# A change to a kernel

A Trainium2 kernel in Tile for eight cores. Each change is traced through the code before it is run; then its result is given, and at the end why.

## The inputs

From the reference program:

~~~python
kernel_name = 'mk_adj_resnorm_d2_adj_r2_983db1'
~~~

The reference program's inputs, by name, type and shape, before any split over the cores:

~~~text
x: bfloat16 [4096, 64]
adj: bfloat16 [4096, 4096]
L0_gnn_relationship_features: bfloat16 [4096, 64]
L0_gnn_W_obj: bfloat16 [64, 64]
L0_gnn_b_obj: bfloat16 [64]
L0_gnn_W_nobj: bfloat16 [64, 64]
L0_gnn_b_nobj: bfloat16 [64]
L0_gnn_W_rel: bfloat16 [64, 64]
L0_gnn_b_rel: bfloat16 [64]
L0_gnn_W_skip: bfloat16 [64, 64]
L0_gnn_b_skip: bfloat16 [64]
L0_gnn_Wa_w: bfloat16 [128, 1]
L0_gnn_Wa_b: bfloat16 [1]
L1_gnn_weight: bfloat16 [64, 64]
L1_gnn_bias: bfloat16 [64]
~~~

## The kernel

This version passes the check below.

~~~python
import concourse.bass as bass
from concourse import mybir
from concourse.masks import make_identity
BF = mybir.dt.bfloat16
F32 = mybir.dt.float32
I16 = mybir.dt.int16
ALU = mybir.AluOpType
AF = mybir.ActivationFunctionType
N, D, NC = 4096, 64, 8
OWN = N // NC
NB = N // 128
MAXN = 100
EPS = 1e-5
WSCALE = float(2 ** 27)
GROUPS = [list(range(NC))]
MESH = ("core_a", "core_b", "hbm")
def input_shard_spec():
    return {"x": (MESH, None), "adj": (MESH, None), "L0_gnn_relationship_features": (MESH, None)}
def kernel(tc, ins, outs):
    nc = tc.nc
    adj, x, r = ins["adj"], ins["x"], ins["L0_gnn_relationship_features"]
    out = outs[0]
    with tc.sbuf_pool(name="sb", bufs=1) as sb, tc.psum_pool(name="ps", bufs=1) as ps, \
            tc.sbuf_pool(name="cb", bufs=4) as cpool:
        xr = sb.tile([128, 4, 2 * D], BF, name="xr")
        nc.sync.dma_start(out=xr[:, :, :D], in_=x[:, :].rearrange("(p t) d -> p t d", p=128))
        rowv = adj[:, :].rearrange("(p t) j -> p t j", t=4)
        rowt = {}
        for c in (3, 2, 1, 0):
            rowt[c] = sb.tile([128, 4, 1024], BF, name=f"row{c}")
            nc.sync.dma_start(out=rowt[c][:], in_=rowv[:, :, c * 1024:(c + 1) * 1024])
        wnb = sb.tile([D, D], BF, name="wnb")
        wcat = sb.tile([128, D], BF, name="wcat")
        wobj = sb.tile([D, D], BF, name="wobj")
        w1 = sb.tile([D, D], BF, name="w1")
        bnb = sb.tile([1, D], BF, name="bnb")
        b3 = sb.tile([3, D], BF, name="b3")
        bias1 = sb.tile([1, D], BF, name="bias1")
        row1 = lambda n: ins[n][:].rearrange("(a d) -> a d", a=1)
        nc.scalar.dma_start(out=wnb[:], in_=ins["L0_gnn_W_nobj"][:, :])
        nc.scalar.dma_start(out=bnb[:], in_=row1("L0_gnn_b_nobj"))
        nc.scalar.dma_start(out=xr[:, :, D:], in_=r[:, :].rearrange("(p t) d -> p t d", p=128))
        nc.scalar.dma_start(out=wcat[:D, :], in_=ins["L0_gnn_W_skip"][:, :])
        nc.scalar.dma_start(out=wcat[D:, :], in_=ins["L0_gnn_W_rel"][:, :])
        nc.scalar.dma_start(out=wobj[:], in_=ins["L0_gnn_W_obj"][:, :])
        for i, n in enumerate(("skip", "obj", "rel")):
            nc.gpsimd.dma_start(out=b3[i:i + 1, :], in_=row1("L0_gnn_b_" + n))
        nc.gpsimd.dma_start(out=w1[:], in_=ins["L1_gnn_weight"][:, :])
        nc.gpsimd.dma_start(out=bias1[:], in_=row1("L1_gnn_bias"))
        ident = sb.tile([128, 128], BF, name="ident")
        make_identity(nc, ident[:])
        tmat = sb.tile([128, 128], BF, name="tmat")
        qmat = sb.tile([128, 128], BF, name="qmat")
        nc.gpsimd.memset(tmat[:], -128.0)
        nc.gpsimd.affine_select(out=tmat[:], in_=tmat[:], pattern=[[-1, 128]], compare_op=ALU.is_ge,
                                fill=0.0, base=0, channel_multiplier=1)
        nc.gpsimd.affine_select(out=tmat[:], in_=tmat[:], pattern=[[-1, 128]], compare_op=ALU.not_equal,
                                fill=128.0 * MAXN, base=0, channel_multiplier=1)
        nc.vector.tensor_scalar(qmat[:], tmat[:], -1.0, -128.0, op0=ALU.mult, op1=ALU.add)
        ones = sb.tile([3, 128], BF, name="ones")
        nc.vector.memset(ones[:], 1.0)
        epst = sb.tile([128, 1], F32, name="epst")
        nc.vector.memset(epst[:], EPS)
        warm = sb.tile([128, 1], F32, name="warm")
        nc.scalar.activation(warm[:], epst[:], AF.Sqrt)
        xT_p = ps.tile([D, 4, 128], BF, name="pt", bufs=2)
        for t in range(4):
            nc.tensor.transpose(xT_p[:, t, :], xr[:, t, :D], ident[:])
        xT = sb.tile([D, 4, 128], BF, name="xT")
        nc.vector.tensor_copy(xT[:], xT_p[:])
        z_p = ps.tile([128, 4, D], F32, name="acc", bufs=2)
        for t in range(4):
            nc.tensor.matmul(z_p[:, t, :], lhsT=xT[:, t, :], rhs=wnb[:], start=True, stop=False)
            nc.tensor.matmul(z_p[:, t, :], lhsT=ones[:1, :], rhs=bnb[:], start=False, stop=True)
        z = sb.tile([128, 4, D], BF, name="z")
        nc.vector.tensor_copy(z[:], z_p[:])
        psend = sb.tile([128, NC, 4, D], BF, name="psend")
        wT = sb.tile([128, NB, OWN], BF, name="wT")
        cprev = [None]
        def l0_chunk(c):
            g = ps.tile([128, 2, 4, D], F32, name="acc", bufs=2)
            for h in range(2):
                for tj in range(4):
                    for tl in range(4):
                        lhs = rowt[c][:, tl, h * 512:(h + 1) * 512].rearrange("l (p t) -> l t p", t=4)[:, tj, :]
                        nc.tensor.matmul(g[:, h, tj, :], lhsT=lhs, rhs=z[:, tl, :], start=(tl == 0), stop=(tl == 3))
            nc.vector.tensor_copy(psend[:, 2 * c:2 * c + 2, :, :], g[:])
        def row_block(b):
            src = rowt[b // 8]
            j0 = (b % 8) * 128
            pt = ps.tile([128, 512], BF, name="pt", bufs=2)
            for t in range(4):
                nc.tensor.transpose(pt[:, t * 128:(t + 1) * 128], src[:, t, j0:j0 + 128], ident[:])
            c = cpool.tile([128, 512], BF, name="c")
            v = ps.tile([128, 512], F32, name="v", bufs=3)
            if cprev[0] is None:
                nc.vector.tensor_scalar(c[:], pt[:], 0.0, None, op0=ALU.not_equal)
                nc.tensor.matmul(v[:], lhsT=tmat[:], rhs=c[:], start=True, stop=True)
            else:
                nc.vector.scalar_tensor_tensor(out=c[:], in0=pt[:], scalar=0.0, in1=cprev[0][:],
                                               op0=ALU.not_equal, op1=ALU.add)
                nc.tensor.matmul(v[:], lhsT=qmat[:], rhs=cprev[0][:], start=True, stop=False)
                nc.tensor.matmul(v[:], lhsT=tmat[:], rhs=c[:], start=False, stop=True)
            nc.scalar.activation(wT[:, b, :].bitcast(I16), v[:], AF.Relu)
            cprev[0] = c
        def layernorm(src, dst_f32, dst_bf, nm):
            st = sb.tile([128, 4, 6], F32, name="st" + nm)
            mv = sb.tile([128, 4, 2], F32, name="mv" + nm)
            sd = sb.tile([128, 4], F32, name="sd" + nm)
            for t in range(4):
                nc.vector.bn_stats(out=st[:, t, :], in_=src[:, t, :])
            for t in range(4):
                nc.vector.bn_aggr(out=mv[:, t, :], in_=st[:, t, :])
            nc.scalar.activation(sd[:], mv[:, :, 1], AF.Sqrt, bias=epst[:])
            nc.vector.reciprocal(sd[:], sd[:])
            for t in range(4):
                nc.vector.tensor_scalar(dst_bf[:, t, :], src[:, t, :], mv[:, t, 0:1], sd[:, t:t + 1],
                                        op0=ALU.subtract, op1=ALU.mult)
            if dst_f32 is not None:
                for t in range(4):
                    nc.gpsimd.tensor_scalar(dst_f32[:, t, :], src[:, t, :], mv[:, t, 0:1], sd[:, t:t + 1],
                                            op0=ALU.subtract, op1=ALU.mult)
        with tc.high_priority() if hasattr(tc, "high_priority") else tc.named_scope("l0"):
            for c in (3, 2, 1, 0):
                l0_chunk(c)
            precv = sb.tile([128, NC, 4, D], BF, name="precv")
            with tc.collective(replica_groups=GROUPS, shared_outs=[precv[:]], sems=1, stream="a") as cc:
                (recv,) = cc.sems
                inc = cc.remote_dma_broadcast_einops(precv[:], psend[:], remote_sem=recv, rearrange="R p S t f -> S p R t f")
                cc.wait_inc(recv, inc, acquire=[precv[:]])
            xrT_p = ps.tile([128, 4, 128], BF, name="pt", bufs=2)
            for t in range(4):
                nc.tensor.transpose(xrT_p[:, t, :], xr[:, t, :], ident[:])
            xrT = sb.tile([128, 4, 128], BF, name="xrT")
            nc.vector.tensor_copy(xrT[:], xrT_p[:])
            y = ps.tile([128, 4, D], F32, name="acc", bufs=2)
            for t in range(4):
                nc.tensor.matmul(y[:, t, :], lhsT=xrT[:, t, :], rhs=wcat[:], start=(t == 0), stop=False, skip_group_check=True)
                nc.tensor.matmul(y[:, t, :], lhsT=xrT[:D, t, :], rhs=wobj[:], start=False, stop=False, skip_group_check=True)
                nc.tensor.matmul(y[:, t, :], lhsT=xrT[:D, t, :], rhs=ident[:D, :D], start=False, stop=False, skip_group_check=True)
                nc.tensor.matmul(y[:, t, :], lhsT=ones[:], rhs=b3[:], start=False, stop=False, skip_group_check=True)
            yf = y[:].rearrange("p t d -> p (t d)")
            for c in range(NC):
                nc.tensor.matmul(yf, lhsT=ident[:], rhs=precv[:, c, :, :].rearrange("p t d -> p (t d)"),
                                 start=False, stop=(c == NC - 1), skip_group_check=True)
            ys = sb.tile([128, 4, D], F32, name="ys")
            nc.vector.tensor_copy(ys[:], y[:])
            x1 = sb.tile([128, 4, D], F32, name="x1")
            x1b = sb.tile([128, 4, D], BF, name="x1b")
            layernorm(ys, x1, x1b, "a")
            x1T_p = ps.tile([D, 4, 128], BF, name="pt", bufs=2)
            for t in range(4):
                nc.tensor.transpose(x1T_p[:, t, :], x1b[:, t, :], ident[:])
            x1T = sb.tile([D, 128, 4], BF, name="x1T")
            nc.vector.tensor_copy(x1T[:].rearrange("d p t -> d t p"), x1T_p[:])
            x1Tf = x1T[:].rearrange("d p t -> d (p t)")
            sp = ps.tile([128, 4, D], F32, name="acc", bufs=2)
            for t in range(4):
                nc.tensor.matmul(sp[:, t, :], lhsT=x1Tf[:, t * 128:(t + 1) * 128], rhs=w1[:], start=True, stop=True)
            smine = sb.tile([128, 4, D], BF, name="smine")
            nc.vector.tensor_copy(smine[:], sp[:])
            sall = sb.tile([128, NC, 4, D], BF, name="sall")
            with tc.collective(replica_groups=GROUPS, shared_outs=[sall[:]], sems=1, stream="b") as cc:
                (recv,) = cc.sems
                cc.remote_dma_broadcast_einops(sall[:], smine[:], remote_sem=recv, repeat="R p t f -> S p R t f")
                cc.wait_inc(recv, 16, acquire=[sall[:]])
        for b in range(NB - 1, -1, -1):
            row_block(b)
        o = ps.tile([128, 4, D], F32, name="o")
        bsc = sb.tile([1, D], BF, name="bsc")
        nc.vector.tensor_scalar(bsc[:], bias1[:], 1.0 / WSCALE, None, op0=ALU.mult)
        for t in range(4):
            nc.tensor.matmul(o[:, t, :], lhsT=ones[:1, :], rhs=bsc[:], start=(t == 0), stop=False, skip_group_check=True)
        for b in range(NB - 1, -1, -1):
            for t in range(4):
                nc.tensor.matmul(o[:, t, :], lhsT=wT[:, b, t * 128:(t + 1) * 128], rhs=sall[:, b // 4, b % 4, :],
                                 start=False, stop=(b == 0), skip_group_check=True)
        zz = sb.tile([128, 4, D], F32, name="zz")
        nc.vector.scalar_tensor_tensor(out=zz[:], in0=o[:], scalar=WSCALE, in1=x1[:], op0=ALU.mult, op1=ALU.add)
        x2 = sb.tile([128, 4, D], BF, name="x2")
        layernorm(zz, None, x2, "b")
        oall = sb.tile([128, NC, 4, D], BF, name="oall")
        with tc.collective(replica_groups=GROUPS, shared_outs=[oall[:]], sems=1, stream="c") as cc:
            (recv,) = cc.sems
            cc.remote_dma_broadcast_einops(oall[:], x2[:], remote_sem=recv, repeat="R p t f -> S p R t f")
            cc.wait_inc(recv, 16, acquire=[oall[:]])
        nc.sync.dma_start(out=out[:, :].rearrange("(r p t) f -> p r (t f)", r=NC, t=4),
                          in_=oall[:].rearrange("p r t f -> p r (t f)"))
~~~

## The check

Each version is built for the chip and then run in the instruction-level simulator with its race detector on. The run must end, and the outputs must be finite and agree with the reference within bounds. A version can fail by a data race, a semaphore race, a deadlock, NaN or inf, wrong values, a read of memory that it has not written, or a refusal by the build. The simulator fills memory that was never written with NaN and refuses most reads of bytes that still belong to an earlier tile. Tile gives a tile its slot at its first write; tiles of one tag take their slots in the order in which the code first writes them, while other ready work may be reordered; a deadlock over slots is found when the kernel is built.

## Change 1, to the kernel above

~~~diff
--- before.py
+++ after.py
@@ -6,6 +6,7 @@
 I16 = mybir.dt.int16
 ALU = mybir.AluOpType
 AF = mybir.ActivationFunctionType
+ET = mybir.EngineType
 N, D, NC = 4096, 64, 8
 OWN = N // NC
 NB = N // 128
@@ -21,14 +22,8 @@
     adj, x, r = ins["adj"], ins["x"], ins["L0_gnn_relationship_features"]
     out = outs[0]
     with tc.sbuf_pool(name="sb", bufs=1) as sb, tc.psum_pool(name="ps", bufs=1) as ps, \
-            tc.sbuf_pool(name="cb", bufs=4) as cpool:
+            tc.sbuf_pool(name="cb", bufs=5) as cpool:
         xr = sb.tile([128, 4, 2 * D], BF, name="xr")
-        nc.sync.dma_start(out=xr[:, :, :D], in_=x[:, :].rearrange("(p t) d -> p t d", p=128))
-        rowv = adj[:, :].rearrange("(p t) j -> p t j", t=4)
-        rowt = {}
-        for c in (3, 2, 1, 0):
-            rowt[c] = sb.tile([128, 4, 1024], BF, name=f"row{c}")
-            nc.sync.dma_start(out=rowt[c][:], in_=rowv[:, :, c * 1024:(c + 1) * 1024])
         wnb = sb.tile([D, D], BF, name="wnb")
         wcat = sb.tile([128, D], BF, name="wcat")
         wobj = sb.tile([D, D], BF, name="wobj")
@@ -37,12 +32,18 @@
         b3 = sb.tile([3, D], BF, name="b3")
         bias1 = sb.tile([1, D], BF, name="bias1")
         row1 = lambda n: ins[n][:].rearrange("(a d) -> a d", a=1)
+        nc.scalar.dma_start(out=xr[:, :, :D], in_=x[:, :].rearrange("(p t) d -> p t d", p=128))
         nc.scalar.dma_start(out=wnb[:], in_=ins["L0_gnn_W_nobj"][:, :])
+        rowv = adj[:, :].rearrange("(p t) j -> p t j", t=4)
+        rowt = {}
+        for k in range(NC - 1, -1, -1):
+            rowt[k] = sb.tile([128, 4, 512], BF, name=f"row{k}")
+            nc.sync.dma_start(out=rowt[k][:], in_=rowv[:, :, k * 512:(k + 1) * 512])
         nc.scalar.dma_start(out=bnb[:], in_=row1("L0_gnn_b_nobj"))
         nc.scalar.dma_start(out=xr[:, :, D:], in_=r[:, :].rearrange("(p t) d -> p t d", p=128))
         nc.scalar.dma_start(out=wcat[:D, :], in_=ins["L0_gnn_W_skip"][:, :])
-        nc.scalar.dma_start(out=wcat[D:, :], in_=ins["L0_gnn_W_rel"][:, :])
-        nc.scalar.dma_start(out=wobj[:], in_=ins["L0_gnn_W_obj"][:, :])
+        nc.gpsimd.dma_start(out=wcat[D:, :], in_=ins["L0_gnn_W_rel"][:, :])
+        nc.gpsimd.dma_start(out=wobj[:], in_=ins["L0_gnn_W_obj"][:, :])
         for i, n in enumerate(("skip", "obj", "rel")):
             nc.gpsimd.dma_start(out=b3[i:i + 1, :], in_=row1("L0_gnn_b_" + n))
         nc.gpsimd.dma_start(out=w1[:], in_=ins["L1_gnn_weight"][:, :])
@@ -56,129 +57,139 @@
                                 fill=0.0, base=0, channel_multiplier=1)
         nc.gpsimd.affine_select(out=tmat[:], in_=tmat[:], pattern=[[-1, 128]], compare_op=ALU.not_equal,
                                 fill=128.0 * MAXN, base=0, channel_multiplier=1)
-        nc.vector.tensor_scalar(qmat[:], tmat[:], -1.0, -128.0, op0=ALU.mult, op1=ALU.add)
         ones = sb.tile([3, 128], BF, name="ones")
-        nc.vector.memset(ones[:], 1.0)
         epst = sb.tile([128, 1], F32, name="epst")
-        nc.vector.memset(epst[:], EPS)
         warm = sb.tile([128, 1], F32, name="warm")
-        nc.scalar.activation(warm[:], epst[:], AF.Sqrt)
-        xT_p = ps.tile([D, 4, 128], BF, name="pt", bufs=2)
-        for t in range(4):
-            nc.tensor.transpose(xT_p[:, t, :], xr[:, t, :D], ident[:])
-        xT = sb.tile([D, 4, 128], BF, name="xT")
-        nc.vector.tensor_copy(xT[:], xT_p[:])
-        z_p = ps.tile([128, 4, D], F32, name="acc", bufs=2)
-        for t in range(4):
-            nc.tensor.matmul(z_p[:, t, :], lhsT=xT[:, t, :], rhs=wnb[:], start=True, stop=False)
-            nc.tensor.matmul(z_p[:, t, :], lhsT=ones[:1, :], rhs=bnb[:], start=False, stop=True)
-        z = sb.tile([128, 4, D], BF, name="z")
-        nc.vector.tensor_copy(z[:], z_p[:])
-        psend = sb.tile([128, NC, 4, D], BF, name="psend")
-        wT = sb.tile([128, NB, OWN], BF, name="wT")
-        cprev = [None]
-        def l0_chunk(c):
-            g = ps.tile([128, 2, 4, D], F32, name="acc", bufs=2)
-            for h in range(2):
+        with tc.manual_schedule(engines={ET.PE, ET.DVE, ET.Activation}):
+            nc.vector.memset(ones[:], 1.0)
+            nc.vector.memset(epst[:], EPS)
+            nc.scalar.activation(warm[:], epst[:], AF.Abs_reciprocal_sqrt)
+            nc.vector.tensor_scalar(qmat[:], tmat[:], -1.0, -128.0, op0=ALU.mult, op1=ALU.add)
+            xT_p = ps.tile([D, 4, 128], BF, name="pt", bufs=2)
+            for t in range(4):
+                nc.tensor.transpose(xT_p[:, t, :], xr[:, t, :D], ident[:])
+            xT = sb.tile([D, 4, 128], BF, name="xT")
+            nc.vector.tensor_copy(xT[:], xT_p[:])
+            z_p = ps.tile([128, 4, D], F32, name="acc", bufs=2)
+            for t in range(4):
+                nc.tensor.matmul(z_p[:, t, :], lhsT=xT[:, t, :], rhs=wnb[:], start=True, stop=False)
+                nc.tensor.matmul(z_p[:, t, :], lhsT=ones[:1, :], rhs=bnb[:], start=False, stop=True)
+            z = sb.tile([128, 4, D], BF, name="z")
+            nc.vector.tensor_copy(z[:], z_p[:])
+            psend = sb.tile([128, NC, 4, D], BF, name="psend")
+            wT = sb.tile([128, NB, OWN], BF, name="wT")
+            todo = {"b": NB - 1, "pend": [], "c": None}
+            def l0_chunk(k):
+                g = ps.tile([128, 4, D], F32, name="acc", bufs=2)
                 for tj in range(4):
                     for tl in range(4):
-                        lhs = rowt[c][:, tl, h * 512:(h + 1) * 512].rearrange("l (p t) -> l t p", t=4)[:, tj, :]
-                        nc.tensor.matmul(g[:, h, tj, :], lhsT=lhs, rhs=z[:, tl, :], start=(tl == 0), stop=(tl == 3))
-            nc.vector.tensor_copy(psend[:, 2 * c:2 * c + 2, :, :], g[:])
-        def row_block(b):
-            src = rowt[b // 8]
-            j0 = (b % 8) * 128
-            pt = ps.tile([128, 512], BF, name="pt", bufs=2)
+                        lhs = rowt[k][:, tl, :].rearrange("l (p t) -> l t p", t=4)[:, tj, :]
+                        nc.tensor.matmul(g[:, tj, :], lhsT=lhs, rhs=z[:, tl, :], start=(tl == 0), stop=(tl == 3))
+                nc.scalar.copy(psend[:, k, :, :], g[:])
+            def rb_front():
+                b = todo["b"]
+                if b < 0:
+                    return
+                todo["b"] = b - 1
+                j0 = (b % 4) * 128
+                pt = ps.tile([128, 512], BF, name="pt", bufs=2)
+                for t in range(4):
+                    nc.tensor.transpose(pt[:, t * 128:(t + 1) * 128], rowt[b // 4][:, t, j0:j0 + 128], ident[:])
+                c = cpool.tile([128, 512], BF, name="c")
+                prev = todo["c"]
+                if prev is None:
+                    nc.vector.tensor_scalar(c[:], pt[:], 0.0, None, op0=ALU.not_equal)
+                else:
+                    nc.vector.scalar_tensor_tensor(out=c[:], in0=pt[:], scalar=0.0, in1=prev[:],
+                                                   op0=ALU.not_equal, op1=ALU.add)
+                todo["c"] = c
+                todo["pend"].append((b, c, prev))
+            def rb_back():
+                if not todo["pend"]:
+                    return
+                b, c, prev = todo["pend"].pop(0)
+                v = ps.tile([128, 512], F32, name="v", bufs=3)
+                if prev is not None:
+                    nc.tensor.matmul(v[:], lhsT=qmat[:], rhs=prev[:], start=True, stop=False)
+                nc.tensor.matmul(v[:], lhsT=tmat[:], rhs=c[:], start=(prev is None), stop=True)
+                nc.scalar.activation(wT[:, b, :].bitcast(I16), v[:], AF.Relu)
+            def rb(n=1):
+                for _ in range(n):
+                    rb_front()
+                    if len(todo["pend"]) > 2 or todo["b"] < 0:
+                        rb_back()
+            def layernorm(src, dst, nm):
+                st = sb.tile([128, 4, 6], F32, name="st" + nm)
+                mv = sb.tile([128, 4, 2], F32, name="mv" + nm)
+                sd = sb.tile([128, 4], F32, name="sd" + nm)
+                for t in range(4):
+                    nc.vector.bn_stats(out=st[:, t, :], in_=src[:, t, :])
+                for t in range(4):
+                    nc.vector.bn_aggr(out=mv[:, t, :], in_=st[:, t, :])
+                nc.scalar.activation(sd[:], mv[:, :, 1], AF.Abs_reciprocal_sqrt, bias=epst[:])
+                for t in range(4):
+                    nc.vector.tensor_scalar(dst[:, t, :], src[:, t, :], mv[:, t, 0:1], sd[:, t:t + 1],
+                                            op0=ALU.subtract, op1=ALU.mult)
+            l0_chunk(7)
+            rb(1)
+            xrT_p = ps.tile([128, 4, 128], BF, name="pt", bufs=2)
             for t in range(4):
-                nc.tensor.transpose(pt[:, t * 128:(t + 1) * 128], src[:, t, j0:j0 + 128], ident[:])
-            c = cpool.tile([128, 512], BF, name="c")
-            v = ps.tile([128, 512], F32, name="v", bufs=3)
-            if cprev[0] is None:
-                nc.vector.tensor_scalar(c[:], pt[:], 0.0, None, op0=ALU.not_equal)
-                nc.tensor.matmul(v[:], lhsT=tmat[:], rhs=c[:], start=True, stop=True)
-            else:
-                nc.vector.scalar_tensor_tensor(out=c[:], in0=pt[:], scalar=0.0, in1=cprev[0][:],
-                                               op0=ALU.not_equal, op1=ALU.add)
-                nc.tensor.matmul(v[:], lhsT=qmat[:], rhs=cprev[0][:], start=True, stop=False)
-                nc.tensor.matmul(v[:], lhsT=tmat[:], rhs=c[:], start=False, stop=True)
-            nc.scalar.activation(wT[:, b, :].bitcast(I16), v[:], AF.Relu)
-            cprev[0] = c
-        def layernorm(src, dst_f32, dst_bf, nm):
-            st = sb.tile([128, 4, 6], F32, name="st" + nm)
-            mv = sb.tile([128, 4, 2], F32, name="mv" + nm)
-            sd = sb.tile([128, 4], F32, name="sd" + nm)
+                nc.tensor.transpose(xrT_p[:, t, :], xr[:, t, :], ident[:])
+            xrT = sb.tile([128, 4, 128], BF, name="xrT")
+            nc.vector.tensor_copy(xrT[:], xrT_p[:])
+            rb(1)
+            y = ps.tile([128, 4, D], F32, name="yo")
             for t in range(4):
-                nc.vector.bn_stats(out=st[:, t, :], in_=src[:, t, :])
-            for t in range(4):
-                nc.vector.bn_aggr(out=mv[:, t, :], in_=st[:, t, :])
-            nc.scalar.activation(sd[:], mv[:, :, 1], AF.Sqrt, bias=epst[:])
-            nc.vector.reciprocal(sd[:], sd[:])
-            for t in range(4):
-                nc.vector.tensor_scalar(dst_bf[:, t, :], src[:, t, :], mv[:, t, 0:1], sd[:, t:t + 1],
-                                        op0=ALU.subtract, op1=ALU.mult)
-            if dst_f32 is not None:
-                for t in range(4):
-                    nc.gpsimd.tensor_scalar(dst_f32[:, t, :], src[:, t, :], mv[:, t, 0:1], sd[:, t:t + 1],
-                                            op0=ALU.subtract, op1=ALU.mult)
-        with tc.high_priority() if hasattr(tc, "high_priority") else tc.named_scope("l0"):
-            for c in (3, 2, 1, 0):
-                l0_chunk(c)
+                nc.tensor.matmul(y[:, t, :], lhsT=xrT[:, t, :], rhs=wcat[:], start=(t == 0), stop=False, skip_group_check=True)
+                nc.tensor.matmul(y[:, t, :], lhsT=xrT[:D, t, :], rhs=wobj[:], start=False, stop=False, skip_group_check=True)
+                nc.tensor.matmul(y[:, t, :], lhsT=xrT[:D, t, :], rhs=ident[:D, :D], start=False, stop=False, skip_group_check=True)
+                nc.tensor.matmul(y[:, t, :], lhsT=ones[:], rhs=b3[:], start=False, stop=False, skip_group_check=True)
+            for k in range(6, -1, -1):
+                l0_chunk(k)
+                if k:
+                    rb(2)
             precv = sb.tile([128, NC, 4, D], BF, name="precv")
             with tc.collective(replica_groups=GROUPS, shared_outs=[precv[:]], sems=1, stream="a") as cc:
                 (recv,) = cc.sems
                 inc = cc.remote_dma_broadcast_einops(precv[:], psend[:], remote_sem=recv, rearrange="R p S t f -> S p R t f")
                 cc.wait_inc(recv, inc, acquire=[precv[:]])
-            xrT_p = ps.tile([128, 4, 128], BF, name="pt", bufs=2)
-            for t in range(4):
-                nc.tensor.transpose(xrT_p[:, t, :], xr[:, t, :], ident[:])
-            xrT = sb.tile([128, 4, 128], BF, name="xrT")
-            nc.vector.tensor_copy(xrT[:], xrT_p[:])
-            y = ps.tile([128, 4, D], F32, name="acc", bufs=2)
-            for t in range(4):
-                nc.tensor.matmul(y[:, t, :], lhsT=xrT[:, t, :], rhs=wcat[:], start=(t == 0), stop=False, skip_group_check=True)
-                nc.tensor.matmul(y[:, t, :], lhsT=xrT[:D, t, :], rhs=wobj[:], start=False, stop=False, skip_group_check=True)
-                nc.tensor.matmul(y[:, t, :], lhsT=xrT[:D, t, :], rhs=ident[:D, :D], start=False, stop=False, skip_group_check=True)
-                nc.tensor.matmul(y[:, t, :], lhsT=ones[:], rhs=b3[:], start=False, stop=False, skip_group_check=True)
+            rb(5)
             yf = y[:].rearrange("p t d -> p (t d)")
             for c in range(NC):
                 nc.tensor.matmul(yf, lhsT=ident[:], rhs=precv[:, c, :, :].rearrange("p t d -> p (t d)"),
                                  start=False, stop=(c == NC - 1), skip_group_check=True)
-            ys = sb.tile([128, 4, D], F32, name="ys")
-            nc.vector.tensor_copy(ys[:], y[:])
-            x1 = sb.tile([128, 4, D], F32, name="x1")
-            x1b = sb.tile([128, 4, D], BF, name="x1b")
-            layernorm(ys, x1, x1b, "a")
+            x1 = sb.tile([128, 4, D], BF, name="x1")
+            layernorm(y, x1, "a")
+            rb(2)
             x1T_p = ps.tile([D, 4, 128], BF, name="pt", bufs=2)
             for t in range(4):
-                nc.tensor.transpose(x1T_p[:, t, :], x1b[:, t, :], ident[:])
+                nc.tensor.transpose(x1T_p[:, t, :], x1[:, t, :], ident[:])
             x1T = sb.tile([D, 128, 4], BF, name="x1T")
-            nc.vector.tensor_copy(x1T[:].rearrange("d p t -> d t p"), x1T_p[:])
+            nc.scalar.copy(x1T[:].rearrange("d p t -> d t p"), x1T_p[:])
             x1Tf = x1T[:].rearrange("d p t -> d (p t)")
             sp = ps.tile([128, 4, D], F32, name="acc", bufs=2)
             for t in range(4):
                 nc.tensor.matmul(sp[:, t, :], lhsT=x1Tf[:, t * 128:(t + 1) * 128], rhs=w1[:], start=True, stop=True)
             smine = sb.tile([128, 4, D], BF, name="smine")
-            nc.vector.tensor_copy(smine[:], sp[:])
+            nc.scalar.activation(smine[:], sp[:], AF.Copy, scale=WSCALE)
             sall = sb.tile([128, NC, 4, D], BF, name="sall")
             with tc.collective(replica_groups=GROUPS, shared_outs=[sall[:]], sems=1, stream="b") as cc:
                 (recv,) = cc.sems
                 cc.remote_dma_broadcast_einops(sall[:], smine[:], remote_sem=recv, repeat="R p t f -> S p R t f")
                 cc.wait_inc(recv, 16, acquire=[sall[:]])
-        for b in range(NB - 1, -1, -1):
-            row_block(b)
-        o = ps.tile([128, 4, D], F32, name="o")
-        bsc = sb.tile([1, D], BF, name="bsc")
-        nc.vector.tensor_scalar(bsc[:], bias1[:], 1.0 / WSCALE, None, op0=ALU.mult)
-        for t in range(4):
-            nc.tensor.matmul(o[:, t, :], lhsT=ones[:1, :], rhs=bsc[:], start=(t == 0), stop=False, skip_group_check=True)
-        for b in range(NB - 1, -1, -1):
+            o = ps.tile([128, 4, D], F32, name="yo")
+            nc.tensor.matmul(o[:].rearrange("p t d -> p (t d)"), lhsT=ident[:], rhs=x1[:].rearrange("p t d -> p (t d)"),
+                             start=True, stop=False, skip_group_check=True)
             for t in range(4):
-                nc.tensor.matmul(o[:, t, :], lhsT=wT[:, b, t * 128:(t + 1) * 128], rhs=sall[:, b // 4, b % 4, :],
-                                 start=False, stop=(b == 0), skip_group_check=True)
-        zz = sb.tile([128, 4, D], F32, name="zz")
-        nc.vector.scalar_tensor_tensor(out=zz[:], in0=o[:], scalar=WSCALE, in1=x1[:], op0=ALU.mult, op1=ALU.add)
-        x2 = sb.tile([128, 4, D], BF, name="x2")
-        layernorm(zz, None, x2, "b")
+                nc.tensor.matmul(o[:, t, :], lhsT=ones[:1, :], rhs=bias1[:], start=False, stop=False, skip_group_check=True)
+            while todo["b"] >= 0 or todo["pend"]:
+                rb(1)
+            for b in range(NB - 1, -1, -1):
+                for t in range(4):
+                    nc.tensor.matmul(o[:, t, :], lhsT=wT[:, b, t * 128:(t + 1) * 128], rhs=sall[:, b // 4, b % 4, :],
+                                     start=False, stop=(b == 0), skip_group_check=True)
+            x2 = sb.tile([128, 4, D], BF, name="x2")
+            layernorm(o, x2, "b")
         oall = sb.tile([128, NC, 4, D], BF, name="oall")
         with tc.collective(replica_groups=GROUPS, shared_outs=[oall[:]], sems=1, stream="c") as cc:
             (recv,) = cc.sems
~~~

### Trace

1. The diff in order.
 - `ET` is added. `cb` goes from 4 to 5 slots, adding one 1 KiB slot per partition.
 - The x load moves to the scalar queue. Four row tiles of `[128,4,1024]` become eight of `[128,4,512]`. `wcat[D:]` and `wobj` move to the gpsimd queue.
 - A `manual_schedule` for PE, DVE and Activation wraps the compute. The memsets, `warm` and `qmat` move inside it.
 - `l0_chunk(k)` makes one receiver per call, and ScalarE copies it to `psend`. `row_block` splits into `rb_front` and `rb_back` with a `pend` queue.
 - `layernorm` uses `Abs_reciprocal_sqrt` and reads PSUM directly; the f32 copy is dropped.
 - `y` and `o` share tag `yo` with one slot. `smine` is scaled by `WSCALE`; x1 and the bias enter `o` through PE.

2. PSUM banks. `pt` 2, `acc` 2, `v` 3 and `yo` 1 make 8. Each tile is at most 2 KiB: `g` is now 4·64·4 = 1024 B, `v` is 512·4 = 2048 B, `pt` is 1024 B. This fits exactly. In SBUF the row tiles still total 8·4 KiB = 32 KiB, `wT` takes 32 KiB, and the other tiles are a few KiB each, so space is not close.

3. Row indices. `rowt[k]` holds columns k·512 onward. Before, chunk c with half h held columns c·1024 + h·512 and went to `psend` slot 2c+h; now slot k holds the same columns. For row blocks, b=31 reads `rowt[7]` with j0=384, b=17 reads `rowt[4]` with j0=128, b=0 reads `rowt[0]` with j0=0. Each is global column b·128, as before.

4. Block count. Fronts: 1 + 1, then k=6..1 with two each makes 14, `rb(5)` makes 19, `rb(2)` makes 21. The `while` does the remaining 11. Front 32 sets `todo["b"]=-1` and leaves two pending after its back; two more `rb(1)` calls skip the front and drain them. All 32 slices of `wT` are written before the final loop reads them.

5. Does the fixed order deadlock over `c`? Number the fronts n=0..31. Backs begin at n=2, so front n is followed by back n-2. Slot reuse at front n frees c(n-5). Its last readers are front n-4 and back n-4 (as `prev`); back n-4 was issued right after front n-2. Every reader precedes the allocation, so five slots suffice.

6. Does another pool tag deadlock? `pt` alternates over `xT_p`, block tiles, `xrT_p` and `x1T_p`. Each is emptied by a DVE or ACT instruction whose inputs were issued earlier. Before `x1T_p`, the two preceding `pt` tiles belong to `rb(2)`; DVE empties them after layernorm "a", which needs `y` and ScalarE's `sd`. ScalarE reaches `sd` after earlier Relu work only. `v` is emptied by Relu right after its matmuls. `acc` passes from `z_p` through the eight `g` tiles to `sp`; each is copied before the second next tile needs its slot. No cycle appears.

7. The `yo` slot: `o` is first written by a matmul with `rhs=x1[:]`. x1 is written by layernorm's four `tensor_scalar` instructions, the last readers of `y`. Hence the slot is free once x1 exists, and that matmul stands later on PE.

8. The collective against PE's fixed order. PE stalls at the `precv` matmuls. Its sender needs all eight `nc.scalar.copy(psend[:, k, :, :], g[:])`, the last after `l0_chunk(0)`, which is earlier on PE and ACT. Stream b needs `smine`, whose matmuls precede the PE reads of `sall`. The chain is the same on all cores. How the collective places its own waits is not printed.

9. PSUM accumulation. The Trainium skill's PSUM page says a first matmul clears the written bits of its whole bank and quadrants. In `y` only t=0 has `start`, and other tags use other banks, so the interleaved `rb` calls cannot clear its bits. In `g` each tj group finishes before the next starts. In `o` the identity matmul covers all 256 columns with `start=True`; everything after adds. In `v` without `prev`, `start=(prev is None)` is True; otherwise the qmat matmul starts. All hold.

10. Scale. The first hit has 12800 = 100·128, as bf16 bits exponent field 100, i.e. 2^-27. Earlier `o` was multiplied by 2^27 after accumulation, with the bias divided by it. Now `smine` carries 2^27, a power of two that loses nothing in bf16, and bias and x1 enter unscaled. The sum is equal. The residual x1 is now bf16 where it was fp32: a relative rounding near 2^-9, while the output passes through bf16 `x2` anyway. Could that leave the bounds? The bounds are not printed, but the error is of the size of the output's own rounding.

11. Normalisation. `Abs_reciprocal_sqrt` of variance plus the `epst` bias gives 1/sqrt(var+eps) for nonnegative input, replacing Sqrt and `reciprocal`. The Trainium skill's ScalarE page warns about `Rsqrt` and `Reciprocal` accuracy; it does not name this function. Its presence in the enum and its accuracy rest on unseen lines.

12. Operands. DVE reads `y` and `o` as a single PSUM input with SBUF pointer scalars. `rb_front` has one PSUM and one SBUF input. ACT reads PSUM and writes bf16 to SBUF. GpSimd no longer computes on anything derived from PSUM. PE operands are all bf16 pairs, with contraction sizes 128, 64, 3 or 1 matching both sides.

13. First writers of moved values. `epst` is memset before `warm` and either layernorm; `ones` before `z_p`; `qmat` before the first back with `prev`. `xr` halves and `wcat` halves are written by separate DMAs to disjoint bytes, and Tile orders their readers by access. `x1T` is fully written by the ScalarE copy through the permuted view before the `sp` matmuls.

14. Weighing: no slot, bank or value fault follows. The riskiest new access is reuse of the one `yo` bank by `o`, closed by the dependence of its first matmul on x1. The residual doubt lies in the activation name and in the scheduling block. Forecast: the version should pass.

Verdict before the run: it passes the check (chance of passing: 82 in 100).

### Result

The version passed the check.

## Why change 1 passed

A near version was refused by the build:

~~~text
AssertionError: tensor_scalar on nc.gpsimd: op0=add and op1=pow must each be one of bypass, add, subtract, mult, max, min, is_equal, is_gt, is_ge, is_le, is_lt, the Pool engine's TENSOR_SCALAR op set (neuron-cc: NCC_IXCG966 "Instruction engine check failed (Pool)"; a bit-vector op pair is a Vector-engine-only form there, NCC_IBIR766). not_equal and the bit-vector ops run on nc.vector.tensor_scalar; divide, pow, mod and abs_max on neither engine's tensor_scalar
~~~

From that version to this one:

~~~diff
--- before.py
+++ after.py
@@ -59,6 +59,10 @@
                                 fill=128.0 * MAXN, base=0, channel_multiplier=1)
         ones = sb.tile([3, 128], BF, name="ones")
+        epst = sb.tile([128, 1], F32, name="epst")
+        warm = sb.tile([128, 1], F32, name="warm")
         with tc.manual_schedule(engines={ET.PE, ET.DVE, ET.Activation}):
             nc.vector.memset(ones[:], 1.0)
+            nc.vector.memset(epst[:], EPS)
+            nc.scalar.activation(warm[:], epst[:], AF.Abs_reciprocal_sqrt)
             nc.vector.tensor_scalar(qmat[:], tmat[:], -1.0, -128.0, op0=ALU.mult, op1=ALU.add)
             xT_p = ps.tile([D, 4, 128], BF, name="pt", bufs=2)
@@ -123,5 +127,5 @@
                 for t in range(4):
                     nc.vector.bn_aggr(out=mv[:, t, :], in_=st[:, t, :])
-                nc.gpsimd.tensor_scalar(sd[:], mv[:, :, 1], EPS, -0.5, op0=ALU.add, op1=ALU.pow)
+                nc.scalar.activation(sd[:], mv[:, :, 1], AF.Abs_reciprocal_sqrt, bias=epst[:])
                 for t in range(4):
                     nc.vector.tensor_scalar(dst[:, t, :], src[:, t, :], mv[:, t, 0:1], sd[:, t:t + 1],
~~~

The place most likely to break is the replacement for `Sqrt` and `reciprocal` in `layernorm`. The near version computed `sd` with `nc.gpsimd.tensor_scalar(sd[:], mv[:, :, 1], EPS, -0.5, op0=ALU.add, op1=ALU.pow)`, and the build refused it. Its message decides the case: on the Pool engine each op of a `tensor_scalar` must belong to the listed set, which has no `pow`, and it adds that `pow` belongs to neither engine's `tensor_scalar`. Moving that line to VectorE would therefore not have helped.

This version writes `nc.scalar.activation(sd[:], mv[:, :, 1], AF.Abs_reciprocal_sqrt, bias=epst[:])`. A ScalarE ACTIVATE computes `func(scale * in + bias)`, so `epst` supplies the added epsilon and the function supplies the power of -0.5, with no ALU `pow`. `nc.vector.memset(epst[:], EPS)` writes all of `epst` before `warm` or either `layernorm` reads it. `mv` and `sd` are SBUF tiles, so reading `y` and `o` from PSUM stays with VectorE.

The run shows that the builder accepts the function and that the values stay within bounds. It does not measure the function's accuracy on silicon.

On a chip. No chip run of this version is shown, and a pass in the simulator leaves that open.

The trace in hindsight. The forecast was right. Step 11 met the deciding line and derived 1/sqrt(var+eps) from function and bias; step 13 closed the write of `epst`. Step 11 left the function's acceptance and accuracy to "unseen lines"; the pass settles the first, and the second within the simulator's bounds. Step 10's doubt about the bf16 residual is settled in the same way.

Recounted: 8 PSUM banks; fronts 2, 14, 19, 21, then 11 to reach 32; 12800 = 100·128 giving 2^-27. Step 12 is false where it says that ACT reads PSUM and writes bf16: the Relu writes int16 through `wT[:, b, :].bitcast(I16)`, and the `sd` activation reads the SBUF tile `mv` and writes fp32. Step 6's "earlier Relu work only" leaves out the earlier `psend` copies on ScalarE. Neither slip changes the outcome. Step 8 rested on unprinted collective waits, and step 14 ranked the `yo` reuse as riskiest, while the near version broke at the normaliser.

To carry over. When a normalisation's inverse square root moves to another engine or op, check that the op belongs to that engine's instruction: the message excludes `pow` from `tensor_scalar` on both Pool and VectorE. Then check that the bias tile of an activation replacing it is written first.
